# A change to a kernel

A Trainium2 kernel in raw Bass. Each change is traced through the code before it is run; then its result is given, and at the end why.

## The inputs

From the reference program:

~~~python
kernel_name = 'mk_gnn_preln_d4_gnn_r8_d6eeb2'
~~~

The reference program's inputs, by name, type and shape:

~~~text
x: float32 [1250, 512]
src: int32 [21250]
dst: int32 [21250]
edge_attr_128: float32 [21250, 128]
edge_weight: float32 [21250]
edge_weight1: float32 [21250, 1]
L0_gnn_W_self: float32 [512, 512]
L0_gnn_W_neigh: float32 [512, 512]
L0_gnn_bias: float32 [512]
L0_gnn_gamma: float32 [512]
L0_gnn_beta: float32 [512]
L1_gnn_W1: float32 [512, 256]
L1_gnn_b1: float32 [256]
L1_gnn_W2: float32 [256, 512]
L1_gnn_b2: float32 [512]
L2_gnn_W1: float32 [512, 640]
L2_gnn_b1: float32 [512]
L2_gnn_W2: float32 [512, 512]
L2_gnn_b2: float32 [512]
L2_gnn_W_ih: float32 [1536, 512]
L2_gnn_W_hh: float32 [1536, 512]
L2_gnn_b_ih: float32 [1536]
L2_gnn_b_hh: float32 [1536]
L2_gnn_gamma: float32 [512]
L2_gnn_beta: float32 [512]
L2_gnn_run_mean: float32 [512]
L2_gnn_run_var: float32 [512]
L3_gnn_W: float32 [512, 512]
L3_gnn_b: float32 [512]
~~~

## The kernel

This version passes the check below. Parts that the changes do not touch are left out, as marked.

~~~python
from contextlib import ExitStack
import numpy as np
import concourse.bass as bass
from concourse import mybir
F32 = mybir.dt.float32
I32 = mybir.dt.int32
F32R = mybir.dt.float32r
BF16 = mybir.dt.bfloat16
ALU = mybir.AluOpType
ACT = mybir.ActivationFunctionType
AX_X = mybir.AxisListType.X
P = 128
# ... lines 13 to 17 left out
NT = -(-N // P)
KT = D // P
LAST = N - (NT - 1) * P
JV = E // P
REST = E - JV * P
COL = 8
J = -(-(JV + 1) // COL) * COL
PAIR = 2 * P
CELLS = NT * NT
# ... lines 27 to 32 left out
SPAN = 512 // (CELLS + 1)
SPANS = -(-J // SPAN)
# ... lines 35 to 54 left out
def build_gnn(nc, x_in, src_in, dst_in, attr_in, w_in, w1_in, w_self, w_neigh, b0, gamma0, beta0,
# ... lines 56 to 60 left out
    stored_blocks = ["w1h", "hh0", "hh1", "hh2", "w3"]
    wt_names = stored_blocks + ["m0", "m1", "m2"]
# ... lines 63 to 69 left out
    ys_dram = nc.dram_tensor("ys", (P, NT * D), F32, kind="Internal").ap()
    adj3_dram = nc.dram_tensor("adj3", (P, AW), F32, kind="Internal").ap()
    w1e_dram = nc.dram_tensor("wt_w1e", (P, D), F32, kind="Internal").ap()
    with ExitStack() as ctx:
        def sb(name, shape, dt=F32):
            return ctx.enter_context(nc.sbuf_tensor(name, shape, dt))
        def sem(name):
            return ctx.enter_context(nc.semaphore(name))
# ... lines 78 to 94 left out
        arena = sb("arena", [P, 2 * AW + 3 * NT * D])
# ... lines 96 to 108 left out
        pay1 = sb("pay1", [P, J, 4])
        idx1 = sb("idx1", [P, J], I32)
        idx2 = sb("idx2", [P, J], I32)
        pay2 = sb("pay2", [P, J, 2])
# ... lines 113 to 116 left out
        mv = sb("mv", [P, NT, 2])
        rstd = sb("rstd", [P, NT])
        one_mv = sb("one_mv", [P, 2])
        one_rstd = sb("one_rstd", [P, 1])
        deg = sb("deg", [P, 2 * NT])
        invc = sb("invc", [P, NT])
        dinv = sb("dinv", [P, NT])
        dmask = sb("dmask", [P, NT])
        tabf = sb("tabf", [P, 4])
        places_at = sb("places_at", [1, WORDS + DST_PAIRS], I32)
        cells_at = places_at[:, 0:WORDS]
        dst_at = places_at[:, WORDS:]
        gidx = sb("gidx", [P, 2 * SPAN], I32)
        cring = tiles[:, 3, 0:2 * SPAN * 4].rearrange("p (a c w) -> p a c w", a=2, c=SPAN)
        pb = [ctx.enter_context(nc.psum_tensor(f"pb{n}", [P, 512], F32)) for n in range(8)]
        adj3 = adj.rearrange("p (m c d) -> p m c d", m=2, c=CELLS)
        wst = g[:, 0:2 * KT * 640].rearrange("p (b k f) -> p b k f", b=2, k=KT)
        B1 = CELLS + 1
# ... lines 135 to 153 stand in the diff
        assert scur[0] <= 2 * AW
        xf = xs.rearrange("p t d -> p (t d)")
        cursor = [0]
        def temp(words, dt=F32):
            a = xf[:, cursor[0]:cursor[0] + words]
            cursor[0] += words
            return a if dt is F32 else a.bitcast(dt)
        srci, dsti = temp(J, I32), temp(J, I32)
# ... lines 162 to 168 stand in the diff
        iob = temp(52).bitcast(BF16)
        iob_f = temp(J)
        tri = temp(P)
        onesq = temp(P)
        ptot = temp(B2)
        pcum = temp(B2)
        before = temp(B1)
        base_i = temp(B1, I32)
        base_t = temp(B1, I32)
        cnts = temp(B1)
        cnti = temp(B1, I32)
        nsup = temp(B1)
        endp = temp(B1)
        offs = temp(B1)
        pidx = temp(3)
        cmp_t = temp(B1)
        assert cursor[0] <= NT * D
        assert GROUP * P + GROUP // 2 * 3 * P <= arena.shape[1] - 3 * AW
# ... lines 187 to 240 left out
        adj_part3 = adj[:, at3:at3 + 2 * NT * P].rearrange("p (b s d) -> p b s d", b=2, s=NT)
        b1_v, bx_v, by_v, bz_v, bw_v, cr_v, cz_v, cn_v = (vec2[:, k] for k in range(8))
        sc_v, sh_v = free[:, 0:D], free[:, D:2 * D]
        mean_v = vec[:, 2]
        var_v = tiles[:, 0]
        one_more = vec[:, 0]
        ering_high = sb_under("ering_high", [P, 2, D], F32R)
        ering = sb("ering", [P, COL, EW])
        assert over_rows + 9 * D <= vec2_start and low.shape[1] == (KT + 1) * D
        gru_high = [[ws_high[:, 0, k] for k in range(KT)],
                    [spare_high[:, 2 + k] for k in range(KT)],
                    [spare_high[:, n] for n in (0, 1, 6, 7)],
                    [ws_high[:, 1, k] for k in range(KT)],
                    [low[:, k * D:(k + 1) * D] for k in range(KT)],
                    [low[:, KT * D:(KT + 1) * D], spare_high[:, 8], ering_high[:, 0], ering_high[:, 1]]]
        loaded = sem("loaded")
        ends_loaded = sem("ends_loaded")
        edges_loaded = sem("edges_loaded")
# ... lines 259 to 264 stand in the diff
        wt_stored = [sem(f"wt_stored{k}") for k in range(2)]
        vec_loaded = sem("vec_loaded")
        const_ready = sem("const_ready")
        zero_ready = sem("zero_ready")
        zeroed = sem("zeroed")
        cells_zeroed = sem("cells_zeroed")
        step = sem("step")
        totals_ready = sem("totals_ready")
        order_ready = [sem(f"order_ready{k}") for k in range(2)]
        sorted_all = sem("sorted_all")
        vec_folded = sem("vec_folded")
        x1_ready = sem("x1_ready")
        square_ready, root_ready = sem("square_ready"), sem("root_ready")
        sums_clear = sem("sums_clear")
        for_act, act_read = sem("for_act"), sem("act_read")
        for_dve, dve_read = sem("for_dve"), sem("dve_read")
        pool_passed = sem("pool_passed")
        c_scattered = [sem(f"c_scattered{a}") for a in range(2)]
# ... lines 283 to 327 left out
        stored = sem("stored")
        blocks = [("w1h", 0), ("hh0", 0), ("hh1", 1), ("hh2", 2), ("w3", 0), ("ih0", 0), ("ih1", 1), ("ih2", 2),
                  ("neigh", 0), ("self", 0)]
        PREFIX2_AFTER = 5
        DINV_AFTER = 1
        BN_AFTER = 4
        BEHIND = 3
        act_jobs = []
        for n, (name, third) in enumerate(blocks):
            act_jobs += [("w", n, k) for k in range(5 if n == 0 else KT)]
            if name[0:2] == "ih":
                act_jobs += [("m", third, k) for k in range(KT)] + [("c", third)]
        for t in range(NT + 1):
            act_jobs += ([("hsT", t)] if t < NT else []) + ([("zs", t - 1)] if t else [])
        h1_jobs = ["deg0", "deg1", ("h1T", 0)]
        for t in range(NT):
            h1_jobs += ([("h1T", t + 1)] if t + 1 < NT else []) + [("g1", t)]
        act_jobs += h1_jobs + [("a1T", t) for t in range(NT)]
# ... lines 346 to 352 stand in the diff
                order += ([(a, t + 2)] if t + 2 < NT else []) + [(y, t)]
            return order
        dve_jobs += [("y0", t) for t in range(NT)]
        dve_jobs += [("x1", t) for t in range(NT)] + sums_then("a1", "y1")
        dve_jobs += [("p2", t) for t in range(NT)]
        for t in range(NT):
            dve_jobs += [("hn", t), ("r", t), ("z", t), ("in", t)]
        dve_jobs += sums_then("agg3", "y3")
        V = numbered(dve_jobs)
        root_jobs = [("he", t) for t in range(NT)]
        for t in range(NT):
            root_jobs += [("y0", t), ("h1", t)] + (["dinv"] if t == DINV_AFTER else [])
        root_jobs += [(kind, t) for t in range(NT) for kind in ("n1", "h2")] + ["bn"] + [("h3", t) for t in range(NT)]
        ROOT = numbered(root_jobs)
        FIRST_ROWS = [5, 6, 7, 8, 0, 1, 2, 3, 4]
        PARTS3 = numbered([("matrix", 0)] + [("row", k) for k in FIRST_ROWS] + [("matrix", 1), ("row", 9)]
                          + [("matrix", t) for t in range(2, NT)])
        wj = {b: A[("w", b, KT - 1 if b else 4)] + 1 for b in range(len(blocks))}
# ... lines 371 to 374 left out
        def dve_bank(job):
            return pb[4 + V[job] % 4]
# ... lines 377 to 387 left out
        def _(sp):
# ... lines 389 to 391 left out
            sp.wait_ge(const_ready, 1)
# ... lines 393 to 402 left out
            part = zd // 6
            dz = dst_rows.rearrange("(p c) w -> p (c w)", p=P)
            for k in range(6):
                sp.dma_start(dz[:, k * part:(k + 1) * part], h.rearrange("p t d -> p (t d)")[:, 0:part]).then_inc(zeroed, 16)
            for n, (name, third) in enumerate(blocks):
# ... lines 408 to 416 left out
                if 1 <= n <= len(stored_blocks):
                    store_weights(sp, n - 1)
                if n == len(blocks) - 1:
                    sp.wait_ge(b2_ready, 1)
                    for k, v in enumerate((b0, gamma0, beta0)):
                        sp.dma_start(vec[:, k], v.rearrange("(a f) -> a f", a=1).to_broadcast([P, D])).then_inc(vec_loaded, 16)
# ... lines 423 to 432 left out
            for t in range(1, NT + 2):
# ... lines 434 to 436 left out
                if t >= 2:
                    sp.wait_ge(dve_read, V[("ys", t - 2)] + 1)
                    sp.dma_start(ys_dram[:, (t - 2) * D:(t - 1) * D], ye[:, t % 2]).then_inc(ye_stored[t % 2], 16)
            sp.wait_ge(c_scattered[0], 16 * SPAN * (SPANS // 2))
            sp.wait_ge(c_scattered[1], 16 * (J - SPAN * (SPANS // 2)))
# ... lines 442 to 446 left out
            sp.wait_ge(for_dve, V[("ys", NT - 1)] + 1)
# ... lines 448 to 450 left out
            sp.wait_ge(dve_read, V[("ys", NT - 1)] + 1)
# ... lines 452 to 454 left out
            turns = J // COL
            def edge_turn(i, last):
                for q in range(2):
                    sp.wait_ge(e_scattered[q], 64 * i)
                    if not last or q == 0:
# ... lines 460 to 492 left out
            sp.wait_ge(for_dve, V[("a1", NT - 1)] + 1)
            sp.dma_start(b1_v, b1_2.rearrange("(a f) -> a f", a=1).to_broadcast([P, D])).then_inc(b1_loaded, 16)
            for v, row in ((bx_v, b_ih[0:D]), (by_v, b_ih[D:2 * D]), (bz_v, b_ih[2 * D:3 * D]),
                           (bw_v, b_hh[2 * D:3 * D]), (sc_v, gamma2), (sh_v, beta2)):
                sp.dma_start(v, row.rearrange("(a f) -> a f", a=1).to_broadcast([P, D])).then_inc(vec2_loaded, 16)
            sp.dma_start(mean_v, mean2.rearrange("(a f) -> a f", a=1).to_broadcast([P, D])).then_inc(vec2_loaded, 16)
# ... lines 499 to 502 left out
            sp.dma_start(var_v, var2.rearrange("(a f) -> a f", a=1).to_broadcast([P, D])).then_inc(vec2_loaded, 16)
            sp.dma_start(vec[:, 0], b_hh[0:D].rearrange("(a f) -> a f", a=1).to_broadcast([P, D])).then_inc(vec2_loaded, 16)
            sp.dma_start(vec[:, 1], b_hh[D:2 * D].rearrange("(a f) -> a f", a=1).to_broadcast([P, D])).then_inc(vec2_loaded, 16)
# ... lines 506 to 517 left out
            for t in range(NT):
# ... lines 519 to 522 left out
                sp.wait_ge(dve_read, V[("p2", t)] + 1)
# ... lines 524 to 536 left out
            sp.dma_start(vec[:, 2], b_3.rearrange("(a f) -> a f", a=1).to_broadcast([P, D])).then_inc(vec_loaded, 16)
            sp.wait_ge(for_dve, V[("hn", NT - 1)] + 1)
# ... lines 539 to 552 left out
        @block.gpsimd
        def _(pool):
            def passed():
                pool.sem_inc(pool_passed, 1)
            nc.gpsimd.memset(srci, 0)
            nc.gpsimd.memset(dsti, NT * P)
            nc.gpsimd.memset(wt_t, 0.0)
            nc.gpsimd.memset(w1t_t, 0.0).then_inc(const_ready, 1)
            nc.gpsimd.iota(iob_f, [[1, J]], base=0, channel_multiplier=0,
                           allow_small_or_imprecise_dtypes=True)
            nc.gpsimd.iota(pidx, [[P, 3]], base=0, channel_multiplier=1,
                           allow_small_or_imprecise_dtypes=True).then_inc(iota_ready, 1)
            nc.gpsimd.memset(ident[:], 1.0).then_inc(const_ready, 1)
            nc.gpsimd.memset(tri, 1.0).then_inc(const_ready, 1)
            pool.wait_ge(const_ready, 3)
            nc.gpsimd.affine_select(out=ident[:], in_=ident[:], compare_op=ALU.is_equal, fill=0.0, base=0,
                                    pattern=[[1, P]], channel_multiplier=-1).then_inc(const_ready, 1)
            nc.gpsimd.affine_select(out=tri, in_=tri, compare_op=ALU.is_gt, fill=0.0, base=0,
# ... lines 571 to 577 stand in the diff
            pool.wait_ge(weights_copied, 1)
            passed()
            def index_span(i, a, n=SPAN):
                at_least(pool, c_scattered[a], 16 * SPAN * i)
                passed()
                c = bass.ds(SPAN * (2 * i + a), n)
                nc.gpsimd.tensor_copy(cring[:, a, 0:n], pay1[:, c, :])
                nc.gpsimd.tensor_copy(gidx[:, SPAN * a:SPAN * a + n], idx1[:, c]).then_inc(cells_indexed, 1)
            def scatter_span(i, a, prepare_next, n=SPAN):
                pool.wait_ge(cells_indexed, 2 * i + a + 1)
                passed()
                for k in range(n):
                    nc.gpsimd.indirect_dma_start(cell_rows[:, :], bass.IndirectOffsetOnAxis(gidx[:, SPAN * a + k:SPAN * a + k + 1], 0),
                                                 cring[:, a, k], None).then_inc(c_scattered[a], 16)
                if prepare_next:
                    prepare_next()
            rest = J - SPAN * (SPANS - 1)
            for n in range(len(BATCHES) - 1):
                first, last = BATCHES[n] // 2, BATCHES[n + 1] // 2 - 1
                final = n == len(BATCHES) - 2
                pool.wait_ge(order_ready[0], n + 1)
                passed()
                index_span(first, 0)
                if last > first:
                    with pool.Fori(first, last) as i:
                        scatter_span(i, 0, lambda: index_span(i, 1))
                        scatter_span(i, 1, lambda: index_span(i + 1, 0))
                scatter_span(last, 0, lambda: index_span(last, 1, rest if final else SPAN))
                scatter_span(last, 1, None, rest if final else SPAN)
# ... lines 607 to 609 left out
            turns = J // COL
# ... lines 611 to 617 left out
            def edges_there(i, q, last=False):
                pool.wait_ge(e_loaded[q], 16 * i + (32 if last and q else 16))
# ... lines 620 to 627 left out
            def weights_turn(i, with_column=None, chunks=TURN):
                for q in range(chunks // 2):
                    pool.wait_ge(dst_hot, TURN // 2 * i + q + 1)
                    hot = ohd(2 * q, 2)
                    nc.gpsimd.tensor_tensor(hot[:, :, 1:3], hot[:, :, 0:1].to_broadcast([P, 2, 2, P]),
                                            cellm[:, bass.ds(TURN * i + 2 * q, 2), 2:4].unsqueeze(3).to_broadcast([P, 2, 2, P]),
                                            ALU.mult).then_inc(weighted, 1)
                    if q == 1 and with_column is not None:
# ... lines 636 to 648 left out
            def scatter_edges(i, q, last=False):
                prepare_edges(i, q)
                edges_there(i, q, last)
# ... lines 652 to 678 left out
        def _(act):
# ... lines 680 to 689 left out
            for n in range(len(blocks)):
                m = n - 2
                if 0 <= m < len(stored_blocks):
                    act.wait_ge(wt_stored[m % 2], 16 * (m // 2 + 1) + (16 if m % 2 == 0 else 0))
                elif m >= 0:
# ... lines 695 to 711 left out
            def one_hot_sources():
                def turn(i, chunks=TURN):
                    for q in range(chunks // 2):
                        at_least(act, block_done, TURN * i + 2 * q - 6)
                        for k in (2 * q, 2 * q + 1):
                            ins = nc.scalar.activation(ohs[:, k], iota1[:], ACT.Abs,
                                                       bias=cellm[:, bass.ds(TURN * i + k, 1), 0:1].rearrange("p a w -> p (a w)"))
                        ins.then_inc(src_distance, 1)
# ... lines 720 to 727 left out
            for t in range(NT):
                if t >= 2:
                    act.wait_ge(for_dve, V[("ys", t - 2)] + 1)
# ... lines 731 to 754 left out
            for t in range(NT):
# ... lines 756 to 771 left out
                if t == 2 * KT:
                    act.wait_ge(for_dve, V[("y0", NT - 1)] + 1)
# ... lines 774 to 776 left out
            act.wait_ge(for_dve, V[("y0", NT - 1)] + 1)
# ... lines 778 to 781 left out
            nc.scalar.dma_start(vec[:, 1], b2_1.rearrange("(a f) -> a f", a=1).to_broadcast([P, D])).then_inc(vec_loaded, 16)
# ... lines 783 to 786 left out
            nc.scalar.dma_start(vec[:, 0, 0:DH], b1_1.rearrange("(a f) -> a f", a=1).to_broadcast([P, DH])).then_inc(vec_loaded, 16)
            def turned1(t):
                if t >= 2:
                    act.wait_ge(for_dve, V[("y1", t - 2)] + 1)
# ... lines 791 to 794 left out
            def h2_turned(t):
                act.wait_ge(for_dve, V[("p2", t - 2)] + 1)
                copy_job(("h2T", t), flat(h2T_high[:, t % 2]))
            turned1(0)
            for t in range(NT):
                if t + 1 < NT:
                    turned1(t + 1)
                if t == NT - 2:
                    act.wait_ge(for_dve, V[("a1", NT - 1)] + 1)
# ... lines 804 to 832 left out
            def turn(i, n, last):
                for k in range(n):
                    c = WIDE * i + k
                    if not last or k + 4 < n:
                        turned_copy(c + 4, k + 4)
                    if not last or k + 1 < n:
# ... lines 839 to 844 left out
            def high_of_turned(kind, t):
                if t:
                    act.wait_ge(for_dve, V[("hn" if kind == "hgT" else "in", t - 1)] + 1)
# ... lines 848 to 852 left out
            def high_matrix(t):
                act.wait_ge(adj3_loaded[t % 2], 16 * (t // 2 + 1))
                if t >= 2:
                    act.wait_ge(for_dve, V[("agg3", t - 2)] + 1)
# ... lines 857 to 867 left out
            for t in range(NT):
# ... lines 869 to 875 left out
                if t == NT - 1:
                    act.wait_ge(for_dve, V[("z", t)] + 1)
# ... lines 878 to 882 left out
                if t == NT - 1:
                    act.wait_ge(for_dve, V[("in", t)] + 1)
# ... lines 885 to 890 left out
            def turned3(t):
                if t >= 2:
                    act.wait_ge(for_dve, V[("y3", t - 2)] + 1)
# ... lines 894 to 903 left out
        def _(pe):
# ... lines 905 to 907 left out
            def to_dve(job):
                at_least(pe, dve_read, V[job] - 3)
                return dve_bank(job)
            def turn_tile(job, tile):
                b = to_act(job)
                k = tile.shape[-1] // P
                for q in range(k):
                    ins = nc.tensor.transpose(b[:, q * P:(q + 1) * P], tile[:, q * P:(q + 1) * P], ident[:])
                ins.then_inc(for_act, 1)
            def sort_products(job, cols):
                b = to_dve(job)
                nc.tensor.matmul(b[:, 0:cols], tri, ptot[:, 0:cols], start=True, stop=True)
                nc.tensor.matmul(b[:, 128:128 + cols], onesq, ptot[:, 0:cols], start=True, stop=True).then_inc(for_dve, 1)
            def linear(job, parts, wide):
                b, done = (to_dve(job), for_dve) if job in V else (to_act(job), for_act)
                n = sum(x.shape[1] for x, _ in parts)
                m = 0
                for x, w in parts:
                    for k in range(x.shape[1]):
                        ins = nc.tensor.matmul(b[:, 0:wide], x[:, k], w[:, k], start=m == 0, stop=m == n - 1)
                        m += 1
                ins.then_inc(done, 1)
            def turn_weights(n):
                pe.wait_ge(raw_loaded[n % 2], 16 * (n // 2 + 1))
                for k in range(5 if n == 0 else KT):
                    b = to_act(("w", n, k))
                    f = (k * P) % 640
                    for o in range(KT):
                        ins = nc.tensor.transpose(b[:, o * P:(o + 1) * P], wst[:, n % 2, o, f:f + P], ident[:])
                    ins.then_inc(for_act, 1)
            def columns(g):
                return min(SPAN, J - SPAN * g)
            def hot_span(g, n):
                return oh1[:, SPAN * g:SPAN * g + n].rearrange("p j b -> p (j b)")
            def count_span(g):
                n = columns(g) * B1
                for job, left in (("before", later[:, SPANS - 1 - g:SPANS - 1 - g + P]), ("total", ones_b)):
# ... lines 945 to 959 stand in the diff
                pe.wait_ge(hot1_ready, q + 1)
                for g in range(O_PARTS[q], O_PARTS[q + 1]):
                    count_span(g)
# ... lines 963 to 971 stand in the diff
                    sort_products("prefix2", B2)
                if blocks[n][0][0:2] == "ih":
                    gate = blocks[n][1]
                    pe.wait_ge(w2_loaded, 16)
                    pe.wait_ge(b2_ready, 1)
                    pe.wait_ge(act_read, wj[n])
                    for k in range(KT + 1):
                        job = ("m", gate, k) if k < KT else ("c", gate)
                        b = to_act(job)
                        for o in range(KT):
                            left = w2_raw[:, o, k * P:(k + 1) * P] if k < KT else b2_wide[:, o]
                            ins = nc.tensor.matmul(b[:], left, ws[:, n % 2, o], start=o == 0, stop=o == KT - 1)
                        ins.then_inc(for_act, 1)
            pe.wait_ge(sorted_all, 1)
            b = to_dve("tables")
            nc.tensor.matmul(b[0:1, 0:P], tabf[:, 0:1], ident[:], start=True, stop=True)
            nc.tensor.matmul(b[0:1, P:2 * P], tabf[:, 1:2], ident[:], start=True, stop=True)
            nc.tensor.matmul(b[0:1, 2 * P:3 * P], tabf[:, 2:3], ident[:], start=True, stop=True)
            nc.tensor.matmul(b[0:1, 3 * P:4 * P], tabf[:, 3:4], ident[:], start=True, stop=True).then_inc(for_dve, 1)
# ... lines 991 to 1005 left out
            for t in range(NT):
# ... lines 1007 to 1010 left out
                linear(("ys", t), [(hT[:, t % 2], ws[:, 1])], D)
# ... lines 1012 to 1015 left out
            def sum_neighbours(job, blocks_of, rows_of, wide):
                b = to_dve(job)
                for s in range(NT):
                    ins = nc.tensor.matmul(b[:, 0:wide], blocks_of[:, s], rows_of[:, s, 0:wide],
                                           start=s == 0, stop=s == NT - 1)
                ins.then_inc(for_dve, 1)
            def sum0(t, tiles_of):
                b = to_dve(("y0", t))
                for s in tiles_of:
                    ins = nc.tensor.matmul(b[:], matrix(0, t)[:, s], ws[:, s // KT, s % KT] if s < 2 * KT else h[:, s],
                                           start=s == 0, stop=s == NT - 1)
                if tiles_of[-1] == NT - 1:
                    ins.then_inc(for_dve, 1)
            def degrees(m):
                pe.wait_ge(deg_ready, m + 1)
                b = to_act(f"deg{m}")
                for t in range(NT):
                    ins = nc.tensor.matmul(b[:, t:t + 1], deg_parts[:, m, t], ones[:], start=True, stop=True)
                ins.then_inc(for_act, 1)
# ... lines 1035 to 1068 left out
            def turn1(t):
                pe.wait_ge(dve_read, V[("a1", t)] + 1)
# ... lines 1071 to 1084 left out
            def linear_parts(job, left_high, left_low, right_high, right_low):
                b = to_dve(job)
                for k in range(KT):
                    nc.tensor.matmul(b[:], left_high[:, k], right_high[:, k], start=k == 0, stop=False)
                    nc.tensor.matmul(b[:], left_high[:, k], right_low[:, k], start=False, stop=False)
                    ins = nc.tensor.matmul(b[:], left_low[:, k], right_high[:, k], start=False, stop=k == KT - 1)
                ins.then_inc(for_dve, 1)
# ... lines 1092 to 1098 left out
            pe.wait_ge(dve_read, V[("p2", NT - 1)] + 1)
# ... lines 1100 to 1129 left out
            def turn(i, n, first, last):
                for k in range(n):
                    if not last or k + 4 < n:
                        t_edges(i + (k + 4) // WIDE, (k + 4) % WIDE)
                    if not last or k + 3 < n:
                        m_edges(i + (k + 3) // WIDE, (k + 3) % WIDE)
                    if not (first and k == 0):
# ... lines 1137 to 1146 left out
            def turn_part(kind, t, tile):
# ... lines 1148 to 1150 left out
                for q in range(KT):
                    ins = nc.tensor.transpose(b[:, q * P:(q + 1) * P], tile[:, q * P:(q + 1) * P], ident[:])
                ins.then_inc(part_turned, 1)
# ... lines 1154 to 1158 left out
            def three_products(t, job, parts, b, first, last):
                bank = to_dve((job, t)) if first else dve_bank((job, t))
                for k in range(KT):
# ... lines 1162 to 1164 left out
                    nc.tensor.matmul(bank[:], parts[0][:, k], high_w, start=first and k == 0, stop=False)
                    nc.tensor.matmul(bank[:], parts[0][:, k], low_w, start=False, stop=False)
                    ins = nc.tensor.matmul(bank[:], parts[1][:, k], high_w, start=False, stop=last and k == KT - 1)
                if last:
                    ins.then_inc(for_dve, 1)
# ... lines 1170 to 1181 left out
            def sum_rows3(t, rows_of, first, last):
                b = to_dve(("agg3", t)) if first else dve_bank(("agg3", t))
                pe.wait_ge(low3, PARTS3[("matrix", t)] + 1)
                for k in rows_of:
                    if t == 0:
                        pe.wait_ge(low3, PARTS3[("row", k)] + 1)
                    for left, right in ((0, 0), (0, 1), (1, 0)):
                        ins = nc.tensor.matmul(b[:], a3[:, t % 2, left, k], h3[:, right, k],
                                               start=first and k == rows_of[0] and left + right == 0,
                                               stop=last and k == rows_of[-1] and left == 1)
                if last:
                    ins.then_inc(for_dve, 1)
            def sum_neighbours3(t):
                sum_rows3(t, FIRST_ROWS + [NT - 1], True, True)
            def turn3(t):
                pe.wait_ge(dve_read, V[("agg3", t)] + 1)
# ... lines 1198 to 1209 left out
                    pe.wait_ge(w3_low, KT)
                pe.wait_ge(agg_low_ready, t + 1)
                linear_parts(("y3", t), hT_high[:, t % 2], agg_low[:, t % 2], ws_high[:, 1], ws_high[:, 0])
        @block.vector
        def _(dve):
            chain = [0]
            def link(ins):
                chain[0] += 1
                ins.then_inc(step, 1)
                dve.wait_ge(step, chain[0])
            vts, vtt, vstt = nc.vector.tensor_scalar, nc.vector.tensor_tensor, nc.vector.scalar_tensor_tensor
            hz = h.rearrange("p t d -> p (t d)")
            zc = (CELL_CHUNKS + SPARE) * 4
            nc.vector.memset(hz[:, 0:zc], 0.0)
            nc.vector.memset(hz[:, zc:], 0.0).then_inc(zero_ready, 1)
            nc.vector.memset(ones_b, 1.0)
            dve.wait_ge(iota_ready, 1)
# ... lines 1227 to 1245 stand in the diff
            nc.vector.tensor_copy(st_f, t_i)
            link(nc.vector.tensor_copy(dt_f, t_j))
            vts(pay1[:, :, 0], st_f, 1.0, -1.0, ALU.add, ALU.mult)
            link(vts(pay1[:, :, 1], dt_f, 1.0, None, ALU.add))
            def whole(b):
                return b[:, 0:SPAN * B1].rearrange("p (j b) -> p b j", j=SPAN)
            dve.wait_ge(for_dve, V["before"] + 1)
            nc.vector.tensor_reduce(before, whole(dve_bank("before")), AX_X, ALU.add).then_inc(dve_read, 1)
            dve.wait_ge(for_dve, V["total"] + 1)
            nc.vector.tensor_reduce(cnts, whole(dve_bank("total")), AX_X, ALU.add).then_inc(dve_read, 1)
            dve.wait_ge(dve_read, V["total"] + 1)
            link(vts(cnts, cnts, float(P - 1), None, ALU.add))
            link(nc.vector.tensor_copy(cnti, cnts))
            link(vts(cnti, cnti, 7, None, ALU.arith_shift_right))
            link(nc.vector.tensor_copy(nsup, cnti))
            link(nc.vector.tensor_tensor_scan(endp, nsup, nsup, 0.0, ALU.add, ALU.max))
            link(vtt(offs, endp, nsup, ALU.subtract))
            link(nc.vector.memset(offs[:, B1 - 1:B1], float(CELL_CHUNKS)))
            link(vstt(before, offs, float(P), before, ALU.mult, ALU.add))
# ... lines 1265 to 1288 stand in the diff
            link(vts(tabf[:, 0:3], tabf[:, 0:3], float(CELLS - 1), float(P), ALU.min, ALU.mult))
            dve.wait_ge(b2_loaded, 16 * KT)
            nc.vector.tensor_copy(b2_wide, b2_col.unsqueeze(2).to_broadcast([P, KT, P])).then_inc(b2_ready, 1)
            nc.vector.tensor_copy(pay2[:].bitcast(I32)[:, :, 0], srci)
            link(vts(pay2[:, :, 1], dt_f, 1.0, -1.0, ALU.add, ALU.mult))
            def places(buckets, bucket_of, chunks, unit, job, idx, tab_cols, width, ready):
                ohb, csb = oh[:, 0:buckets], cs[:, 0:buckets]
                link(vtt(ohb, iob[:, 0:buckets].unsqueeze(2).to_broadcast([P, buckets, J]),
                         bucket_of.unsqueeze(1).to_broadcast([P, buckets, J]), ALU.is_equal))
                flat_oh = ohb.rearrange("p b j -> p (b j)")
                flat_cs = csb.rearrange("p b j -> p (b j)")
                link(nc.vector.tensor_tensor_scan(flat_cs, flat_oh, flat_oh, 0.0, ALU.add, ALU.max))
                link(nc.vector.tensor_copy(pcum[:, 0:buckets], csb[:, :, J - 1]))
                nc.vector.tensor_copy(ptot[:, 0:1], pcum[:, 0:1])
                vtt(ptot[:, 1:buckets], pcum[:, 1:buckets], pcum[:, 0:buckets - 1],
                    ALU.subtract).then_inc(totals_ready, 1)
                b = dve_bank(job)
                dve.wait_ge(for_dve, V[job] + 1)
                link(vts(cnts[:, 0:buckets], b[:, 128:128 + buckets], float(unit - 1), None, ALU.add))
# ... lines 1308 to 1313 left out
                link(vts(offs[:, 0:buckets], offs[:, 0:buckets], float(unit), None, ALU.mult))
                link(nc.vector.memset(offs[:, buckets - 1:buckets], float(chunks * P)))
# ... lines 1316 to 1318 left out
                ins = vts(offs[:, 0:buckets], offs[:, 0:buckets], -1.0, None, ALU.add)
                ins.then_inc(dve_read, 1)
                dve.wait_ge(dve_read, V[job] + 1)
                for lo in range(0, J, width):
                    c = slice(lo, lo + width)
                    part = sel[:, 0:buckets * width].rearrange("p (b j) -> p b j", b=buckets)
                    for q in range(buckets):
                        ins = vstt(part[:, q], csb[:, q, c], offs[:, q:q + 1], ohb[:, q, c], ALU.add, ALU.mult)
                    link(ins)
                    link(nc.vector.tensor_reduce(sum_a[:, c], part.rearrange("p b j -> p j b"), AX_X, ALU.add))
                    link(nc.vector.tensor_copy(t_i[:, c], sum_a[:, c]))
                    link(vts(t_j[:, c], t_i[:, c], 7, None, ALU.arith_shift_right))
                    link(vts(t_i[:, c], t_i[:, c], P - 1, None, ALU.bitwise_and))
                    link(nc.vector.tensor_copy(sum_a[:, c], t_i[:, c]))
                    link(nc.vector.tensor_copy(sum_b[:, c], t_j[:, c]))
                    link(vstt(sum_a[:, c], sum_a[:, c], float(chunks + SPARE), sum_b[:, c], ALU.mult, ALU.add))
                    nc.vector.tensor_copy(idx[:, c], sum_a[:, c]).then_inc(ready, 1)
                for n, col in enumerate(tab_cols):
                    link(vts(cmp_t[:, 0:buckets - 1], endp[:, 0:buckets - 1], pidx[:, n:n + 1], None, ALU.is_le))
                    link(nc.vector.tensor_reduce(tabf[:, col:col + 1], cmp_t[:, 0:buckets - 1], AX_X, ALU.add))
            places(B2, dt_b, DST_CHUNKS, PAIR, "prefix2", idx2, [3], J, order_ready[1])
            vts(tabf[:, 3:4], tabf[:, 3:4], float(NT - 1), float(D), ALU.min, ALU.mult).then_inc(sorted_all, 1)
# ... lines 1341 to 1346 left out
            def layernorm(job, dst, src):
# ... lines 1348 to 1350 left out
                link(vts(dst, src, one_mv[:, 0:1], one_rstd[:], ALU.subtract, ALU.mult))
            def read(job, emit):
                dve.wait_ge(for_dve, V[job] + 1)
                emit(dve_bank(job)).then_inc(dve_read, 1)
                dve.wait_ge(dve_read, V[job] + 1)
# ... lines 1356 to 1364 left out
            b = dve_bank("tables")
            dve.wait_ge(for_dve, V["tables"] + 1)
# ... lines 1367 to 1370 left out
            vts(top, four[:, :, 3], float(1 << 2 * FIELD), None, ALU.mult)
            link(vstt(four[:, :, 1], four[:, :, 2], float(1 << FIELD), four[:, :, 1], ALU.mult, ALU.add))
            link(vstt(four[:, :, 1], four[:, :, 0], 1.0 / (1 << FIELD), four[:, :, 1], ALU.mult, ALU.add))
# ... lines 1374 to 1376 left out
            nc.vector.tensor_copy(dst_at, b[0:1, 3 * P:3 * P + DST_PAIRS]).then_inc(dve_read, 1)
            dve.wait_ge(dve_read, V["tables"] + 1)
# ... lines 1379 to 1381 left out
            for t in range(NT):
# ... lines 1383 to 1386 left out
                read(("ys", t), lambda b: vtt(ye[:, t % 2], b[:], vec[:, 0], ALU.add))
# ... lines 1388 to 1401 left out
            def hot(i, k):
                vtt(ohd(k % TURN, 2)[:, :, 0], counting.unsqueeze(1).to_broadcast([P, 2, P]),
                    cellm[:, bass.ds(PLACED * i + k, 2), 1:2].to_broadcast([P, 2, P]), ALU.is_equal).then_inc(dst_hot, 1)
            def table_values(table, last):
                _, values = nc.values_load_multi_w_load_instructions(
                    table, engines=[mybir.EngineType.DVE], min_val=0, max_val=last,
                    skip_runtime_bounds_check_because="the table's entries are counts, cut to the last place by a minimum")
# ... lines 1409 to 1444 left out
            def degree(m, group):
                for s in range(1, NT):
                    for n, part in enumerate(group):
                        blocks_of = adj3[:, m, part.start * NT:part.stop * NT].rearrange("p (t s) d -> p t s d", s=NT)
                        total = deg_parts[:, m, part]
# ... lines 1450 to 1452 left out
                        ins = vtt(total, blocks_of[:, :, 0] if s == 1 else total, blocks_of[:, :, s], ALU.add)
                        ins.then_inc(step, 1)
# ... lines 1455 to 1465 left out
            for t in range(NT):
# ... lines 1467 to 1470 left out
                read(("y0", t), lambda b: vstt(y, b[:], invc[:, t:t + 1], y, ALU.mult, ALU.add))
# ... lines 1472 to 1474 left out
                link(vstt(y, y, one_mv[:, 0:1], vec[:, 1], ALU.subtract, ALU.mult))
# ... lines 1476 to 1478 left out
                vstt(xs[:, t], y, one_rstd[:], xs[:, t], ALU.mult, ALU.add).then_inc(step, 1)
# ... lines 1480 to 1484 left out
                vts(mv[:, t, 0:1], mv[:, t, 0:1], rstd[:, t:t + 1], -1.0, ALU.mult, ALU.mult).then_inc(norm_ready, 1)
                if t == DINV_AFTER:
# ... lines 1487 to 1490 left out
                    link(vtt(dinv[:], dinv[:], dmask[:], ALU.mult))
                    dve.sem_inc(dinv_ready, 1)
            dve.wait_ge(vec_loaded, 80)
            for t in range(NT):
                x = x1[:, t]
                read(("x1", t), lambda b: vtt(x, b[:, 0:DH], g1[:, t], ALU.add))
                link(vstt(x, x, dinv[:, t:t + 1], vec[:, 0, 0:DH], ALU.mult, ALU.add))
                vts(x, x, 0.0, dinv[:, t:t + 1], ALU.max, ALU.mult).then_inc(x1_ready, 1)
# ... lines 1499 to 1512 left out
            for t in range(NT):
# ... lines 1514 to 1519 left out
                read(("y1", t), lambda b: vstt(y, b[:], dinv[:, t:t + 1], vec[:, 1], ALU.mult, ALU.add))
                link(nc.vector.tensor_tensor_reduce(h[:, t], y, y, 1.0, 0.0, ALU.mult, ALU.add, one_rstd[:]))
                inverse_root(("n1", t), one_rstd[:], vts(one_rstd[:], one_rstd[:], 1e-24, None, ALU.max))
                link(vstt(xs[:, t], y, one_rstd[:], xs[:, t], ALU.mult, ALU.add))
# ... lines 1524 to 1542 left out
            link(vtt(sc_v, sc_v, var_v, ALU.mult))
            link(vtt(mean_v, mean_v, sc_v, ALU.mult))
# ... lines 1545 to 1553 left out
            def low(i, k):
# ... lines 1555 to 1557 left out
                vstt(low_part[:, k % 4], rows[:, k % GROUP], 0.0, high[:, k % 4].bitcast(F32), ALU.max, ALU.subtract).then_inc(msg_ready, 1)
# ... lines 1559 to 1565 left out
            def turn(i, n, first, last):
                pairs = WIDE // 2
                for k in range(n):
                    if not last or k + 2 < n:
                        message(i + (k + 2) // WIDE, (k + 2) % WIDE)
                    if not last or k + 1 < n:
                        low(i + (k + 1) // WIDE, (k + 1) % WIDE)
                    if k % 2 == 1 and not (first and k == 1):
                        add_sums(i if k > 1 else i - 1, (k // 2 - 1) % pairs)
                if last:
# ... lines 1576 to 1603 left out
            for t in range(NT):
# ... lines 1605 to 1607 left out
                def without_gates():
                    link(vtt(m, h[:, t], one_more, ALU.mult))
                    link(vtt(rest, rest, m, ALU.add))
                    link(vtt(rest, rest, sh_v, ALU.add))
                    link(vstt(m, cn_v, count, bz_v, ALU.mult, ALU.add))
# ... lines 1613 to 1617 left out
                for gate, name, c_v, b_v in ((r, "r", cr_v, bx_v), (z, "z", cz_v, by_v)):
                    read((name, t), lambda b: vstt(gate, c_v, count, b[:], ALU.mult, ALU.add))
# ... lines 1620 to 1623 left out
                link(vtt(n, n, r, ALU.mult))
                dve.wait_ge(gate_out, 3 * t + 2)
                link(vtt(z, z, sc_v, ALU.mult))
# ... lines 1627 to 1636 left out
                link(vtt(n, n, z, ALU.mult))
# ... lines 1638 to 1689 left out
~~~

## The check

Each version is built for the chip and then run in the instruction-level simulator with its race detector on. The run must end, and the outputs must be finite and agree with the reference within bounds. A version can fail by a data race, a semaphore race, a deadlock, NaN or inf, wrong values, a read of memory that it has not written, or a refusal by the build. The simulator fills memory that was never written with NaN and refuses most reads of bytes that still belong to an earlier tile.

## Change 1, to the kernel above

~~~diff
--- before.py
+++ after.py
@@ -135,19 +135,22 @@
         B2 = NT + 1
         O_PARTS = [0, 9, 18, 27, SPANS]
         BATCHES = [0, 2, 6, 14, 24, SPANS]
+        SUMMED = [0, 2, 6, 10, 14, 19, 24, 29, SPANS]
+        HALF = P // 2
         scur = [0]
         def sort_part(words, dt=F32):
             a = adj[:, scur[0]:scur[0] + words]
             scur[0] += words
             return a if dt is F32 else a.bitcast(dt)
-        oh1 = sort_part(B1 * J // 2, BF16).rearrange("p (j b) -> p j b", j=J)
+        oh1 = sort_part(B1 * SPAN * SPANS // 2, BF16).rearrange("p (j b) -> p j b", j=SPAN * SPANS)
+        sums1 = sort_part(B1 * SPANS // 2, BF16).rearrange("p (g b) -> p g b", g=SPANS)
+        more1 = sort_part(B1 * SPAN // 2 + 1, BF16)[:, 0:B1 * SPAN].rearrange("p (g b) -> p g b", g=SPAN)
         picked = sort_part(2 * SPAN * B1).rearrange("p (a j b) -> p a j b", a=2, j=SPAN)
         row_of = sort_part(SPANS * P // 2, BF16).rearrange("p (g m) -> p g m", g=SPANS)
         later = sort_part((P + SPANS) // 2 + 1, BF16)
         below = sort_part(P // 2, BF16)
         ones_b = sort_part(P // 2, BF16)
-        base_b = sort_part(B1 + 1, BF16)
-        base_hi, base_lo = base_b[:, 0:B1], base_b[:, B1 + 1:2 * B1 + 1]
+        base_b = sort_part(B1 // 2 + 1, BF16)[:, 0:B1]
         oh = sort_part(B2 * J // 2, BF16).rearrange("p (b j) -> p b j", b=B2)
         cs = sort_part(B2 * J // 2, BF16).rearrange("p (b j) -> p b j", b=B2)
         sel = sort_part(B2 * J)
@@ -162,7 +165,9 @@
         t_i = temp(J, I32)
         t_j = temp(J, I32)
         st_f, dt_f = temp(J), temp(J)
-        cell_b = temp(J // 2).bitcast(BF16)
+        cell_b = temp(SPAN * SPANS // 2).bitcast(BF16)
+        own, same = temp(SPAN * SPANS), temp(SPAN * SPANS)
+        row_p = temp(1)
         dt_b = temp(J // 2).bitcast(BF16)
         wt_t, w1t_t = temp(J), temp(J)
         sum_a, sum_b = temp(J), temp(J)
@@ -259,6 +264,7 @@
         iota_ready = sem("iota_ready")
         sort_const = sem("sort_const")
         hot1_ready = sem("hot1_ready")
+        sums1_ready = sem("sums1_ready")
         weights_copied = sem("weights_copied")
         base_ready = sem("base_ready")
         raw_loaded = [sem(f"raw_loaded{k}") for k in range(2)]
@@ -346,7 +352,7 @@
         act_jobs += [("h2T", t) for t in range(NT)]
         act_jobs += [("agg3T", t) for t in range(NT)]
         A = numbered(act_jobs)
-        dve_jobs = ["before", "total"] + [("slot", g) for g in range(SPANS)] + ["prefix2", "tables"] + [("ys", t) for t in range(NT)]
+        dve_jobs = ["before", "total"] + [("slot", n) for n in range(len(SUMMED) - 1)] + ["prefix2", "tables"] + [("ys", t) for t in range(NT)]
         def sums_then(a, y):
             order = [(a, 0), (a, 1)]
             for t in range(NT):
@@ -571,7 +577,11 @@
                                     pattern=[[1, P]], channel_multiplier=-1).then_inc(const_ready, 1)
             nc.gpsimd.iota(iota1[:], [[1, P]], base=1, channel_multiplier=0,
                            allow_small_or_imprecise_dtypes=True).then_inc(const_ready, 1)
-            nc.gpsimd.memset(onesq, 1.0).then_inc(const_ready, 1)
+            nc.gpsimd.memset(onesq, 1.0)
+            nc.gpsimd.memset(own, 0.0)
+            nc.gpsimd.memset(base_b, 0.0)
+            nc.gpsimd.memset(cell_b[:, J:], 0.0)
+            nc.gpsimd.memset(oh1[:, J:].rearrange("p j b -> p (j b)"), 0.0).then_inc(const_ready, 1)
             nc.gpsimd.memset(ones[:], 1.0).then_inc(const_ready, 1)
             pool.wait_ge(cells_zeroed, 16)
             passed()
@@ -945,15 +955,15 @@
                     ins = nc.tensor.matmul(dve_bank(job)[:, 0:n], left, hot_span(g, columns(g)), start=g == 0, stop=g == SPANS - 1)
                     if g == SPANS - 1:
                         ins.then_inc(for_dve, 1)
-            def rank_span(g):
-                b = to_dve(("slot", g))
-                n = columns(g)
-                nc.tensor.matmul(b[:, 0:n * B1], below, hot_span(g, n), start=True, stop=False)
-                for k in range(1, n):
-                    nc.tensor.matmul(b[:, k * B1:n * B1], ones_b, hot_span(g, n - k), start=False, stop=False)
-                for part in (base_hi, base_lo):
-                    ins = nc.tensor.matmul(b[:, 0:n * B1], row_of[:, g], part.unsqueeze(1).to_broadcast([P, n, B1]),
-                                           start=False, stop=part is base_lo)
+            def rank_spans(n):
+                b = to_dve(("slot", n))
+                first, last = SUMMED[n], SUMMED[n + 1]
+                pe.wait_ge(sums1_ready, n + 1)
+                nc.tensor.matmul(b[:, 0:(last - first) * B1], below, sums1[:, first:last].rearrange("p g b -> p (g b)"),
+                                 start=True, stop=False)
+                for g in range(first, last):
+                    ins = nc.tensor.matmul(b[:, (g - first) * B1:(g - first + 1) * B1], row_of[:, g], base_b,
+                                           start=False, stop=g == last - 1)
                 ins.then_inc(for_dve, 1)
             pe.wait_ge(sort_const, 1)
             for q in range(len(O_PARTS) - 1):
@@ -963,9 +973,16 @@
             pe.wait_ge(const_ready, 8)
             pe.wait_ge(base_ready, 1)
             for n in range(len(blocks)):
-                if n <= len(stored_blocks):
-                    for g in range(4 * n, 4 * n + 4 if n < len(stored_blocks) else SPANS):
-                        rank_span(g)
+                if n < 2:
+                    rank_spans(n)
+                elif n == 2:
+                    rank_spans(2)
+                    rank_spans(3)
+                elif n < 5:
+                    rank_spans(n + 1)
+                elif n == 5:
+                    rank_spans(6)
+                    rank_spans(7)
                 turn_weights(n)
                 if n == PREFIX2_AFTER:
                     pe.wait_ge(totals_ready, 1)
@@ -1227,19 +1244,21 @@
             nc.vector.tensor_copy(iob, iob_f[:, 0:104])
             vts(below, iob_f[:, 0:P], pidx[:, 0:1], None, ALU.is_gt)
             vts(later[:, 0:SPANS + P], iob_f[:, 0:SPANS + P], float(SPANS), None, ALU.is_ge)
+            link(vts(row_p, pidx[:, 0:1], float(HALF), float(-HALF), ALU.is_ge, ALU.mult))
+            vtt(row_p, row_p, pidx[:, 0:1], ALU.add)
             dve.wait_ge(ends_loaded, 16 * 4)
             vts(t_i, srci, 7, None, ALU.arith_shift_right)
             link(vts(t_j, dsti, 7, None, ALU.arith_shift_right))
             nc.vector.tensor_copy(st_f, t_i)
             link(nc.vector.tensor_copy(dt_f, t_j))
-            link(vstt(cell_b, dt_f, float(NT), st_f, ALU.mult, ALU.add))
+            link(vstt(cell_b[:, 0:J], dt_f, float(NT), st_f, ALU.mult, ALU.add))
             dve.sem_inc(sort_const, 1)
             for q in range(len(O_PARTS) - 1):
                 c = slice(SPAN * O_PARTS[q], min(SPAN * O_PARTS[q + 1], J))
                 n = c.stop - c.start
                 vtt(oh1[:, c], iob[:, 0:B1].unsqueeze(1).to_broadcast([P, n, B1]),
                     cell_b[:, c].unsqueeze(2).to_broadcast([P, n, B1]), ALU.is_equal).then_inc(hot1_ready, 1)
-            vts(row_of, iob_f[:, 0:SPANS].unsqueeze(2).to_broadcast([P, SPANS, P]), pidx[:, 0:1], None, ALU.is_equal)
+            vts(row_of, iob_f[:, 0:SPANS].unsqueeze(2).to_broadcast([P, SPANS, P]), row_p, None, ALU.is_equal)
             nc.vector.tensor_copy(dt_b, dt_f)
             vts(t_i, srci, P - 1, None, ALU.bitwise_and)
             link(vts(t_j, dsti, P - 1, None, ALU.bitwise_and))
@@ -1265,24 +1284,54 @@
             link(nc.vector.tensor_copy(base_i, before))
             vts(base_t, base_i, 255, None, ALU.bitwise_and)
             link(vts(base_i, base_i, 65280, None, ALU.bitwise_and))
-            nc.vector.tensor_copy(base_lo, base_t)
-            nc.vector.tensor_copy(base_hi, base_i).then_inc(base_ready, 1)
+            nc.vector.tensor_copy(base_b[HALF:HALF + SPANS], base_t[0:SPANS])
+            nc.vector.tensor_copy(base_b[0:SPANS], base_i[0:SPANS]).then_inc(base_ready, 1)
+            def sum_spans(n):
+                first, last = SUMMED[n], SUMMED[n + 1]
+                hot5 = oh1[:, SPAN * first:SPAN * last].rearrange("p (g j) b -> p g j b", j=SPAN)
+                total, more = sums1[:, first:last], more1[:, 0:last - first]
+                vtt(total, hot5[:, :, 0], hot5[:, :, 1], ALU.add)
+                link(vtt(more, hot5[:, :, 2], hot5[:, :, 3], ALU.add))
+                link(vtt(total, total, hot5[:, :, 4], ALU.add))
+                vtt(total, total, more, ALU.add).then_inc(sums1_ready, 1)
+            def pick_spans(n):
+                first, last = SUMMED[n], SUMMED[n + 1]
+                b = dve_bank(("slot", n))
+                dve.wait_ge(for_dve, V[("slot", n)] + 1)
+                for span in range(first, last):
+                    k = min(SPAN, J - SPAN * span)
+                    ins = vtt(picked[:, span % 2, 0:k],
+                              b[:, (span - first) * B1:(span - first + 1) * B1].unsqueeze(1).to_broadcast([P, k, B1]),
+                              oh1[:, SPAN * span:SPAN * span + k], ALU.mult)
+                    if span < last - 1:
+                        link(ins)
+                    else:
+                        ins.then_inc(dve_read, 1)
+                        dve.wait_ge(dve_read, V[("slot", n)] + 1)
+                    link(nc.vector.tensor_reduce(sum_a[:, SPAN * span:SPAN * span + k], picked[:, span % 2, 0:k], AX_X, ALU.add))
+            sum_spans(0)
+            cell5, own5, same5 = (a.rearrange("p (g j) -> p g j", j=SPAN) for a in (cell_b, own, same))
+            dve.wait_ge(const_ready, 7)
+            link(vtt(own5[:, :, 1:], cell5[:, :, 1:], cell5[:, :, 0:SPAN - 1], ALU.is_equal))
+            for d in range(2, SPAN):
+                link(vtt(same5[:, :, d:], cell5[:, :, d:], cell5[:, :, 0:SPAN - d], ALU.is_equal))
+                link(vtt(own5[:, :, d:], own5[:, :, d:], same5[:, :, d:], ALU.add))
             for n in range(len(BATCHES) - 1):
                 c = slice(SPAN * BATCHES[n], min(SPAN * BATCHES[n + 1], J))
-                for span in range(BATCHES[n], BATCHES[n + 1]):
-                    k = min(SPAN, J - SPAN * span)
-                    dve.wait_ge(for_dve, V[("slot", span)] + 1)
-                    vtt(picked[:, span % 2, 0:k], dve_bank(("slot", span))[:, 0:k * B1].rearrange("p (j b) -> p j b", j=k),
-                        oh1[:, SPAN * span:SPAN * span + k], ALU.mult).then_inc(dve_read, 1)
-                    dve.wait_ge(dve_read, V[("slot", span)] + 1)
-                    link(nc.vector.tensor_reduce(sum_a[:, SPAN * span:SPAN * span + k], picked[:, span % 2, 0:k], AX_X, ALU.add))
-                link(nc.vector.tensor_copy(t_i[:, c], sum_a[:, c]))
+                for m in range(SUMMED.index(BATCHES[n]), SUMMED.index(BATCHES[n + 1])):
+                    if 2 <= m < len(SUMMED) - 2:
+                        sum_spans(m + 1)
+                    pick_spans(m)
+                link(vtt(t_i[:, c], sum_a[:, c], own[:, c], ALU.add))
                 link(vts(t_j[:, c], t_i[:, c], 7, None, ALU.arith_shift_right))
                 link(vts(t_i[:, c], t_i[:, c], P - 1, None, ALU.bitwise_and))
                 link(nc.vector.tensor_copy(sum_a[:, c], t_i[:, c]))
                 link(nc.vector.tensor_copy(sum_b[:, c], t_j[:, c]))
                 link(vstt(sum_a[:, c], sum_a[:, c], float(CELL_CHUNKS + SPARE), sum_b[:, c], ALU.mult, ALU.add))
                 nc.vector.tensor_copy(idx1[:, c], sum_a[:, c]).then_inc(order_ready[0], 1)
+                if n == 0:
+                    sum_spans(1)
+                    sum_spans(2)
             for col in range(3):
                 link(vts(cmp_t[:, 0:CELLS], endp[:, 0:CELLS], pidx[:, col:col + 1], None, ALU.is_le))
                 link(nc.vector.tensor_reduce(tabf[:, col:col + 1], cmp_t[:, 0:CELLS], AX_X, ALU.add))
~~~

### Trace

1. Hunks in order.
- Constants: adds SUMMED = [0,2,6,10,14,19,24,29,SPANS] and HALF = 64.
- adj parts: oh1 is padded to SPAN*SPANS columns; sums1 and more1 are new; base_hi/base_lo become one base_b.
- xs temps: cell_b is padded; own, same and row_p are new.
- Semaphore sums1_ready is new. DVE jobs: 8 "slot" jobs replace SPANS of them.
- Pool: memsets of own, base_b, cell_b[:, J:] and oh1[:, J:] join the onesq memset under one const_ready increment.
- PE: rank_span becomes rank_spans (sums1, row_of, base_b), with a new schedule over blocks.
- DVE: row_p is computed; row_of compares with row_p; base_b is filled in two partition ranges; sum_spans, pick_spans and the own computation are new.

2. Constants. FIRST_ROWS holds 0..8 and there is a row 9, so NT = 10, CELLS = 100, B1 = 101, SPAN = 5. `iob_f[:, 0:SPANS + P]` and a non-empty `cell_b[:, J:]` fit J = 168, SPANS = 34 (E itself is in left-out lines). Then SPAN*SPANS = 170 and the last SUMMED group is 29..34, five spans, 505 columns ≤ 512. more1 has five groups, which is enough.

3. Space. sort_part: oh1 8585, sums1 1717, more1 253, picked 1010, row_of 2176 words; the rest printed is about 4,000. This is well under 2*AW, since adj3 alone has 2*100 blocks of 128 words. The temps sum to roughly 3,600 words against NT*D = 5120. Both are guarded by asserts and both hold.

4. Ranking arithmetic. `later` gives output row m the counts of spans g < m, so base row g belongs to span g. row_p is p for p < 64 and p-64 above. row_of[p, g] is one at p = g and p = 64+g. base_b carries the high part (multiples of 256 with a small quotient) in rows 0..33 and the low part (≤255) in 64..97, all exact in bf16. `below @ sums1` counts lower partitions over all five columns, and own counts equal cells in earlier columns of the same partition. Together these give a unique rank. own: d = 1 writes columns 1.., d = 2,3,4 add; column 0 stays at the memset zero. Values hold.

5. Do zero rows matter? Partitions 34..63 and 98..127 of base_b are multiplied by zero weights; NaN there would survive. Pool's memset of base_b fills them, and PE waits `const_ready, 8` before reading. Closed for PE.

6. Operand rules. `tensor_copy(base_b[HALF:HALF + SPANS], base_t[0:SPANS])` has one SBUF input at partition 0 and output at 64, so it is not the two-input quadrant hazard. pick_spans has one PSUM and one SBUF input. The memsets on Pool touch SBUF only.

7. PSUM groups. Slot 0: the first matmul covers 202 columns with start=True, then 101-column pieces with start=False accumulate where the bits are set. stop is set only on the last piece; the Trainium skill's PSUM page says last_mm behaves like 0x0, so on the chip earlier pieces are complete. All matmuls are on PE in program order and for_dve rides on the last.

8. Could PE and DVE deadlock? V: before 0, total 1, slots 2..9, prefix2 10, tables 11. PE order is slot 0 (n=0), 1 (n=1), 2 and 3 (n=2), 4, 5, then 6 and 7 (n=5), then prefix2, matching V. DVE: sum 0; pick 0; sums 1, 2; pick 1; m=2: sum 3, pick 2; m=3: sum 4, pick 3; m=4: sum 5; m=5: sum 6; m=6: sum 7; m=7: pick 7. Slot 3 needs sums1_ready 4, produced after pick 1, which needs only slot 1. Slot 7 needs 8, produced before pick 6. Bank reuse, slot 7: dve_read ≥ 6, meaning slots through 3 read. No cycle.

9. DVE read-after-write. row_p's first op is linked; the second is followed by several links before row_of reads it. In sum_spans, total then `link(more)`, then `link(total)`, then the final add. PE waits sums1_ready n+1. pick_spans links each reduce, so reuse of picked (slot span % 2) is safe.

10. Pool memsets against other accesses. const_ready order: wt/w1t 1, ident 2, tri 3, two selects 4 and 5, iota1 6, the group ending in oh1 7, ones 8. own is written by DVE after `dve.wait_ge(const_ready, 7)`, so ordered. cell_b[:, J:] is disjoint from the DVE write `cell_b[:, 0:J]` and is read after that wait. oh1[:, J:] is skipped by count_span through columns(g), and first read in sum_spans(7), after the wait.

11. base_b: is Pool's `memset(base_b, 0.0)` ordered before DVE's two tensor_copy writes? The copies precede sum_spans(0), and the const_ready wait stands after sum_spans(0). So that wait does not cover them. Earlier DVE waits must be examined:
- `iota_ready, 1`: incremented at the pidx iota, before the base_b memset in Pool's queue.
- `ends_loaded, 64`: SP's printed wait ahead of its loads is `const_ready, 1`. Lines 393 to 402 are left out.
- `for_dve` for "before" and "total": PE printed waits are sort_const (set by DVE) and hot1_ready (set by DVE). `pe.wait_ge(const_ready, 8)` comes after count_span, hence after those increments. Lines 905 to 907 are left out, and to_act, which is not printed elsewhere, has to be defined.
- dve_read and step are DVE's own.
None carries const_ready 7.

12. Effect. The memset covers all 128 partitions of base_b; DVE writes 0..33 and 64..97 of it. Two engines write the same bytes with no edge. The old code had no Pool write there: base_hi and base_lo were DVE's alone. The overview page of the Trainium skill says engines run independently and synchronize only through semaphores. In time the memset very probably lands first, since Pool has only a short list ahead and DVE has DMA waits and 34 spans of counting; but that is timing and not order. If late, bases would be zeroed.

13. Remaining places. tabf, idx1 and order_ready counts (five increments) are unchanged. `t_i` takes sum_a + own, integers, exact. prefix2 and tables follow by V. Nothing else is found.

14. Weighing. Arithmetic, schedule, banks and space hold on the printed lines. The one fault is the write-write pair on base_b, Pool memset against DVE copies, with the closing wait too late in DVE's stream. Values would likely come out right, so the race detector would be the first to object. The reservation is an unseen wait in SP's left-out lines. The forecast is a data race.

Verdict before the run: it fails with a data race (chance of passing: 24 in 100).

### Result

The version failed with a data race.

~~~text
RaceCondition: Single-core race (core 0)
WRITE(arena) without proper synchronization with prior op WRITE(arena) which is Pool instruction #19, but this WRITE is only synchronized with Pool instructions through #11.
Prior Instruction I-508 :  PL Memset out=[dt.bfloat16@arena_set+27902:[[81920, 128], [1, 101]]] mode=Const constant=0 
Current Instruction I-6571 : DVE TensorCopy wait:S[step]>=17 out=[dt.bfloat16@arena_set+5270782:[[81920, 34], [1, 101]]] in=[dt.int32@arena_set+28490:[[40960, 34], [1, 101]]] 
~~~

## Trying a fix

Steps 11 and 12 found it. Pool instruction #19 is `memset(base_b, 0.0)`, 101 bf16 columns on 128 partitions; I-6571 is the DVE copy of 34 partitions into `base_b`. DVE is ordered only through Pool #11, so its `const_ready` wait has to precede both copies.

~~~diff
--- before.py
+++ after.py
@@ -1285,4 +1285,5 @@
             vts(base_t, base_i, 255, None, ALU.bitwise_and)
             link(vts(base_i, base_i, 65280, None, ALU.bitwise_and))
+            dve.wait_ge(const_ready, 7)
             nc.vector.tensor_copy(base_b[HALF:HALF + SPANS], base_t[0:SPANS])
             nc.vector.tensor_copy(base_b[0:SPANS], base_i[0:SPANS]).then_inc(base_ready, 1)
@@ -1312,5 +1313,4 @@
             sum_spans(0)
             cell5, own5, same5 = (a.rearrange("p (g j) -> p g j", j=SPAN) for a in (cell_b, own, same))
-            dve.wait_ge(const_ready, 7)
             link(vtt(own5[:, :, 1:], cell5[:, :, 1:], cell5[:, :, 0:SPAN - 1], ALU.is_equal))
             for d in range(2, SPAN):
~~~

The seventh `const_ready` increment rides on the `oh1` tail memset, behind the `base_b` memset in Pool's queue, so the moved wait orders both copies and still precedes the uses of `own` and the tails. Pool's printed path to it waits on nothing from DVE, so no deadlock appears. Space and counts stay. The main risk is a second fault hidden behind the first, such as unlinked reuse of `more1` or a left-out access to the shifted temporaries. Chance of passing: 77 in 100.

The patched version failed with a data race.

~~~text
RaceCondition: Single-core race (core 0)
WRITE(arena) without proper synchronization with prior op READ(arena) which is DVE instruction #66, but this WRITE is only synchronized with DVE instructions through #65.
Prior Instruction I-6621 : DVE TensorTensor wait:S[step]>=37 out=[dt.bfloat16@arena_set+17372:[[81920, 128], [1, 404]]] in=[dt.bfloat16@arena_set+17372:[[81920, 128], [1, 404]], dt.bfloat16@arena_set+20604:[[81920, 128], [1, 404]]] op=AluOpType.add  update:S[sums1_ready]++1
Current Instruction I-6623 : DVE TensorTensor out=[dt.bfloat16@arena_set+20604:[[81920, 128], [1, 404]]] in=[dt.bfloat16@arena_set+3232:[[81920, 128], [505, 4], [1, 101]], dt.bfloat16@arena_set+3333:[[81920, 128], [505, 4], [1, 101]]] op=AluOpType.add  update:S[step]++1
~~~

### A second try, on top of the first

The run shows that the `base_b` race is gone and another that it hid appears. After the first batch, `sum_spans(1)` runs directly before `sum_spans(2)`. DVE #66, I-6621, is the final add of `sum_spans(1)`: it writes at 17372, which is 17170 + 2 * 101, so `sums1[:, 2:6]`, and reads `more1` at 20604. I-6623 belongs to `sum_spans(2)`: its input at 3232 is column 32 of `oh1`, third of span 6, and it rewrites `more1`. The final add increments only `sums1_ready`, and DVE waits on nothing between, so it is synchronized only through #65. The change reuses one scratch without that wait. A wait on the add's own increment, inside `sum_spans`, covers every call. Elsewhere the printed reuses of `picked` and `same` follow linked readers.

~~~diff
--- before.py
+++ after.py
@@ -1296,4 +1296,5 @@
                 link(vtt(total, total, hot5[:, :, 4], ALU.add))
                 vtt(total, total, more, ALU.add).then_inc(sums1_ready, 1)
+                dve.wait_ge(sums1_ready, n + 1)
             def pick_spans(n):
                 first, last = SUMMED[n], SUMMED[n + 1]
~~~

Calls come in the order 0 to 7 and each adds one to `sums1_ready`, so the wait for `n + 1` is met by the add just issued and cannot deadlock. It orders the read of `more1` before the next write, and PE's waits keep their counts. No space changes. What remains is a third hidden fault: the partial PSUM groups, the partition-shifted copies or left-out users of the moved temporaries. Chance of passing: 80 in 100.

The patched version passed the check.

The runs confirm both faults: after the first try the `base_b` race was gone and `more1` was reported, and after the second the check passed; the patched version was not run on a chip. The patch cures the `base_b` race and ends the report on `more1`. It gives up `sum_spans(0)` running ahead of Pool's fills, and DVE now waits after every final add, though the reported reuse follows one call. The line of the second try was not tested without the first try.

## Why change 1 failed

The deciding rule, from the overview page of the Trainium skill, is that engines synchronize only through semaphores. Before the change DVE alone wrote the base rows and `more1` did not exist. A chip has no order between the two `base_b` writes either: a late memset would zero the base counts and misplace the sorted edges. Early Pool work makes that unlikely in time, but nothing excludes it (not run).

The second rule is that a scratch buffer may be rewritten only after its last reader is covered by a wait or an explicit drain, on the same engine too where the check asks for it. For `more1` the runs show only what the check reports: the reader and the rewriter are both DVE instructions in program order, with a third DVE instruction between them, and nothing here shows that a chip would go wrong there.

The trace in hindsight. The forecast was right; step 11 decided it, by going through DVE's earlier waits and finding none that carries `const_ready` 7. Step 11 left SP's and PE's unprinted lines open; the message settles that they bring no order past Pool #11.

Step 13's "Nothing else is found" is false: the second run reported `more1`. Step 14's "The one fault is the write-write pair on base_b" is false for the same reason. Step 9 looked inside one call of `sum_spans` and not at two in a row.

The patched version keeps another DVE write after a DVE read with no wait between, `vts(base_t, base_i, 255, None, ALU.bitwise_and)` and then `link(vts(base_i, base_i, 65280, None, ALU.bitwise_and))`, and passed. So a missing wait alone did not bring a report there.

To carry over. When a change adds a fill on one engine before partial writes by another, find the wait that orders that fill, through its own increment, one on a later compute or drain instruction of its engine or a chain of waits, and check that it stands ahead of the first write, not only ahead of later readers. For a helper with a shared scratch buffer, also trace two calls back to back.
